# A change to a kernel

A Trainium2 kernel in Tile for eight cores. Each change is traced through the code before it is run; then its result is given, and at the end why.

## The inputs

From the reference program:

~~~python
kernel_name = 'mk_flamingo_gated_d1_seqx_r4_1fc376'
~~~

The reference program's inputs, by name, type and shape, before any split over the cores:

~~~text
x: bfloat16 [16, 128, 1024]
ctx_4096: bfloat16 [16, 128, 1024]
mask_1x1xSxS2_ff0: bfloat16 [1, 1, 128, 128]
g_xattn: bfloat16 [1]
g_ffn: bfloat16 [1]
L0_xattn_q_proj_w: bfloat16 [4096, 1024]
L0_xattn_k_proj_w: bfloat16 [1024, 1024]
L0_xattn_v_proj_w: bfloat16 [1024, 1024]
L0_xattn_o_proj_w: bfloat16 [1024, 4096]
L0_xattn_q_norm_w: bfloat16 [128]
L0_xattn_k_norm_w: bfloat16 [128]
L0_ffn_A: bfloat16 [64, 16, 1024]
L0_ffn_B: bfloat16 [64, 1024, 16]
L0_ffn_Wr: bfloat16 [64, 1024]
~~~

## The kernel

This version passes the check below.

~~~python
from contextlib import ExitStack
from concourse import mybir
from concourse.masks import make_identity
BF = mybir.dt.bfloat16
F32 = mybir.dt.float32
ACT = mybir.ActivationFunctionType
ALU = mybir.AluOpType
X = mybir.AxisListType.X
P = 128
D = 1024
NB = 2
TOK = 256
KVH = 8
REP = 4
HD = 128
NE = 64
RANK = 16
EPS = 1e-5
def input_shard_spec():
    c = ("core_a", "core_b", "hbm")
    return {"x": (c, None, None), "ctx_4096": (c, None, None)}
def kernel(tc, ins, outs):
    nc = tc.nc
    x = ins["x"]
    ctx = ins["ctx_4096"]
    mask = ins["mask_1x1xSxS2_ff0"]
    wq = ins["L0_xattn_q_proj_w"]
    wk = ins["L0_xattn_k_proj_w"]
    wv = ins["L0_xattn_v_proj_w"]
    wo = ins["L0_xattn_o_proj_w"]
    wa = ins["L0_ffn_A"]
    wb = ins["L0_ffn_B"]
    wr = ins["L0_ffn_Wr"]
    out = outs[0]
    with ExitStack() as es:
        const = es.enter_context(tc.sbuf_pool(name="const", bufs=1))
        wk2 = es.enter_context(tc.sbuf_pool(name="wk2", bufs=2))
        wes = es.enter_context(ExitStack())
        wopool = wes.enter_context(tc.sbuf_pool(name="wopool", bufs=8))
        res = es.enter_context(ExitStack())
        wpool = res.enter_context(tc.sbuf_pool(name="wpool", bufs=4, side="right"))
        ps = es.enter_context(tc.psum_pool(name="ps", bufs=1))
        ident = const.tile([P, P], BF, name="ident")
        make_identity(nc, ident[:])
        ones = const.tile([P, 1], BF, name="ones")
        nc.vector.memset(ones[:], 1.0)
        ctxT = wk2.tile([P, 8, TOK], BF, name="ch", bufs=1)
        nc.sync.dma_start_transpose(ctxT[:], ctx[:, :, :].rearrange("b t d -> (b t) d"))
        def wchunk(src, pool=wpool):
            t = pool.tile([P, 4096], BF, name="w")
            rows, cols = src.shape
            v = t[:].rearrange("p (c r) -> p c r", r=rows)
            nc.sync.dma_start_transpose(v, src)
            return v
        wkT = [wchunk(wk[h * 512:(h + 1) * 512, :]) for h in range(2)]
        g2 = const.tile([P, 2], BF, name="g2")
        nc.gpsimd.dma_start(g2[:, 0:1], ins["g_xattn"][:].partition_broadcast(P))
        nc.gpsimd.dma_start(g2[:, 1:2], ins["g_ffn"][:].partition_broadcast(P))
        nw = const.tile([P, 2], BF, name="nw")
        nc.gpsimd.dma_start(nw[:, 0:1], ins["L0_xattn_q_norm_w"][:].rearrange("(p o) -> p o", o=1))
        nc.gpsimd.dma_start(nw[:, 1:2], ins["L0_xattn_k_norm_w"][:].rearrange("(p o) -> p o", o=1))
        xb = const.tile([P, NB, D], BF, name="xb")
        nc.gpsimd.dma_start(xb[:], x[:, :, :].rearrange("b t d -> t b d"))
        maskb = const.tile([P, P], BF, name="maskb")
        nc.gpsimd.dma_start(maskb[:], mask[:, :, :, :].rearrange("a b q k -> (a b q) k"))
        wvT = [wchunk(wv[h * 512:(h + 1) * 512, :]) for h in range(2)]
        th = const.tile([P, 2], F32, name="th")
        nc.scalar.activation(th[:], g2[:], ACT.Tanh)
        wqk = const.tile([P, 1], F32, name="wqk")
        nc.vector.tensor_tensor(wqk[:], nw[:, 0:1], nw[:, 1:2], ALU.mult)
        epsb = const.tile([P, 2], F32, name="epsb")
        nc.vector.memset(epsb[:, 0:1], EPS)
        nc.vector.memset(epsb[:, 1:2], EPS * HD)
        def rsqrt_into(dst, src, scale, eps_ap):
            nc.scalar.activation(dst, src, ACT.Ln, scale=scale, bias=eps_ap)
            nc.scalar.activation(dst, dst, ACT.Exp, scale=-0.5)
        kT = const.tile([P, NB, KVH, P], BF, name="kT")
        kn = wk2.tile([P, NB, D], BF, name="km", bufs=1)
        for h in range(2):
            for b in range(NB):
                pk = ps.tile([P, 4, HD], F32, name="acc", bufs=3)
                for i in range(8):
                    nc.tensor.matmul(pk[:].rearrange("p a b -> p (a b)"), lhsT=ctxT[:, i, b * P:(b + 1) * P],
                                     rhs=wkT[h][:, i, :], start=(i == 0), stop=(i == 7))
                sq = wk2.tile([P, 4, HD], F32, name="ksq")
                nc.scalar.activation(sq[:], pk[:], ACT.Square)
                ss = wk2.tile([P, 4], F32, name="kss")
                nc.vector.tensor_reduce(ss[:], sq[:], X, ALU.add)
                rk = wk2.tile([P, 4], F32, name="rk")
                rsqrt_into(rk[:], ss[:], 1.0 / HD, epsb[:, 0:1])
                nc.vector.tensor_tensor(
                    kn[:, b, h * 512:(h + 1) * 512].rearrange("p (a b) -> p a b", b=HD), pk[:],
                    rk[:].unsqueeze(2).to_broadcast([P, 4, HD]), ALU.mult)
        for b in range(NB):
            pt = ps.tile([P, D], BF, name="pt", bufs=1)
            for g in range(KVH):
                nc.tensor.transpose(pt[:, g * P:(g + 1) * P], kn[:, b, g * P:(g + 1) * P], ident[:])
            nc.vector.tensor_scalar(kT[:, b, :, :], pt[:].rearrange("p (g t) -> p g t", g=KVH), wqk[:], None, ALU.mult)
        v = const.tile([P, NB, D], BF, name="v")
        for h in range(2):
            for b in range(NB):
                pv = ps.tile([P, 512], F32, name="acc", bufs=3)
                for i in range(8):
                    nc.tensor.matmul(pv[:], lhsT=ctxT[:, i, b * P:(b + 1) * P], rhs=wvT[h][:, i, :],
                                     start=(i == 0), stop=(i == 7))
                nc.scalar.copy(v[:, b, h * 512:(h + 1) * 512], pv[:])
        def layernorm_T(src, dstT_b):
            st = wk2.tile([P, 2, 6], F32, name="st")
            for i in range(2):
                nc.vector.bn_stats(st[:, i, :], src[:, i * 512:(i + 1) * 512])
            mv = wk2.tile([P, 2], F32, name="mv")
            nc.vector.bn_aggr(mv[:], st[:])
            rs = wk2.tile([P, 1], F32, name="rs")
            rsqrt_into(rs[:], mv[:, 1:2], 1.0, epsb[:, 0:1])
            hn = wk2.tile([P, D], BF, name="hn")
            nc.vector.tensor_scalar(hn[:], src, mv[:, 0:1], rs[:], ALU.subtract, ALU.mult)
            pt = ps.tile([P, D], BF, name="pt", bufs=1)
            for i in range(8):
                nc.tensor.transpose(pt[:, i * P:(i + 1) * P], hn[:, i * P:(i + 1) * P], ident[:])
            nc.scalar.copy(dstT_b, pt[:].rearrange("p (i t) -> p i t", i=8))
        hT = const.tile([P, 8, TOK], BF, name="hT")
        for b in range(NB):
            layernorm_T(xb[:, b, :], hT[:, :, b * P:(b + 1) * P])
        aT = const.tile([P, KVH * REP, TOK], BF, name="aT")
        def qproj(g):
            w = wchunk(wq[g * 512:(g + 1) * 512, :])
            qT = wk2.tile([P, REP, TOK], BF, name="qT")
            q2 = wk2.tile([P, REP, TOK], BF, name="q2")
            for hp in range(2):
                pq = ps.tile([P, 2, TOK], F32, name="acc", bufs=3)
                for hh in range(2):
                    h = hp * 2 + hh
                    for i in range(8):
                        nc.tensor.matmul(pq[:, hh, :], lhsT=w[:, i, h * P:(h + 1) * P], rhs=hT[:, i, :],
                                         start=(i == 0), stop=(i == 7))
                nc.vector.tensor_copy(qT[:, hp * 2:hp * 2 + 2, :], pq[:])
                nc.scalar.activation(q2[:, hp * 2:hp * 2 + 2, :], pq[:], ACT.Square)
            pss = ps.tile([P, NB, REP], F32, name="ss", bufs=1)
            for b in range(NB):
                for h in range(REP):
                    nc.tensor.matmul(pss[:, b, h:h + 1], lhsT=q2[:, h, b * P:(b + 1) * P], rhs=ones[:],
                                     start=True, stop=True)
            rq = wk2.tile([P, NB, REP], F32, name="rq")
            rsqrt_into(rq[:], pss[:], 1.0, epsb[:, 1:2])
            return qT, rq
        def attn(g, qT, rq):
            for b in range(NB):
                sc = ps.tile([P, REP, P], F32, name="sc", bufs=2)
                for h in range(REP):
                    nc.tensor.matmul(sc[:, h, :], lhsT=qT[:, h, b * P:(b + 1) * P], rhs=kT[:, b, g, :],
                                     start=True, stop=True)
                s = wk2.tile([P, REP, P], F32, name="s")
                for h in range(REP):
                    nc.vector.scalar_tensor_tensor(s[:, h, :], sc[:, h, :], rq[:, b, h:h + 1], maskb[:],
                                                   ALU.mult, ALU.add)
                nm = wk2.tile([P, REP], F32, name="nm")
                nc.vector.tensor_reduce(nm[:], s[:], X, ALU.max, negate=True)
                e = wk2.tile([P, REP, P], BF, name="e")
                sm = wk2.tile([P, REP], F32, name="sm")
                for h in range(REP):
                    nc.scalar.activation(e[:, h, :], s[:, h, :], ACT.Exp, bias=nm[:, h:h + 1],
                                         accum_out=sm[:, h:h + 1])
                rc = wk2.tile([P, REP], F32, name="rc")
                nc.vector.reciprocal(rc[:], sm[:])
                pn = wk2.tile([P, REP, P], BF, name="pn")
                nc.vector.tensor_tensor(pn[:], e[:], rc[:].unsqueeze(2).to_broadcast([P, REP, P]), ALU.mult)
                pt = ps.tile([P, D], BF, name="pt", bufs=1)
                for h in range(REP):
                    nc.tensor.transpose(pt[:, h * P:(h + 1) * P], pn[:, h, :], ident[:])
                pT = wk2.tile([P, REP * P], BF, name="pT")
                nc.vector.tensor_copy(pT[:], pt[:, :REP * P])
                av = ps.tile([P, REP * P], F32, name="av", bufs=1)
                nc.tensor.matmul(av[:], lhsT=v[:, b, g * P:(g + 1) * P], rhs=pT[:], start=True, stop=True)
                nc.scalar.copy(aT[:, g * REP:(g + 1) * REP, b * P:(b + 1) * P],
                               av[:].rearrange("p (h t) -> p h t", h=REP))
        prev = qproj(0)
        for g in range(KVH):
            nxt = qproj(g + 1) if g + 1 < KVH else None
            attn(g, *prev)
            prev = nxt
        woT = [wchunk(wo[:, g * 512:(g + 1) * 512], wopool) for g in range(KVH)]
        waT = const.tile([P, 8, D], BF, name="waT")
        nc.sync.dma_start_transpose(waT[:], wa[:, :, :].rearrange("k r d -> (k r) d"))
        wrT = const.tile([P, 8, NE], BF, name="wrT")
        nc.sync.dma_start_transpose(wrT[:], wr[:, :])
        res.close()
        bpool = es.enter_context(tc.sbuf_pool(name="bpool", bufs=1, side="right", reuse_waits="tile"))
        bt = bpool.tile([P, 16 * D + 8], BF, name="bt")
        wbv = wb[:, :, :].rearrange("k d r -> k (d r)")
        nc.gpsimd.dma_start(bt[0::2, 8:8 + 16 * D], wbv)
        nc.gpsimd.dma_start(bt[1::2, 0:16 * D], wbv)
        x1 = const.tile([P, NB, D], F32, name="x1")
        h2T = wk2.tile([P, 8, TOK], BF, name="ch", bufs=1)
        for b in range(NB):
            po = [ps.tile([P, 512], F32, name="acc", bufs=3) for _ in range(2)]
            for c in range(KVH * REP):
                for h in range(2):
                    nc.tensor.matmul(po[h][:], lhsT=aT[:, c, b * P:(b + 1) * P],
                                     rhs=woT[c // 4][:, c % 4, h * 512:(h + 1) * 512],
                                     start=(c == 0), stop=(c == KVH * REP - 1))
            for h in range(2):
                sl = slice(h * 512, (h + 1) * 512)
                nc.vector.scalar_tensor_tensor(x1[:, b, sl], po[h][:], th[:, 0:1], xb[:, b, sl], ALU.mult, ALU.add)
            layernorm_T(x1[:, b, :], h2T[:, :, b * P:(b + 1) * P])
        mine = wk2.tile([P, NB, D], BF, name="km", bufs=1)
        for b in range(NB):
            pr = ps.tile([P, NE], F32, name="ss", bufs=1)
            for i in range(8):
                nc.tensor.matmul(pr[:], lhsT=h2T[:, i, b * P:(b + 1) * P], rhs=wrT[:, i, :], start=(i == 0), stop=(i == 7))
            s0 = wk2.tile([P, NE], F32, name="s0")
            nc.vector.tensor_copy(s0[:], pr[:])
            m1 = wk2.tile([P, 8], F32, name="m1")
            nc.vector.max(m1[:], s0[:])
            s1 = wk2.tile([P, NE], F32, name="s1")
            nc.vector.match_replace(s1[:], m1[:], s0[:], -3.0e38)
            m2 = wk2.tile([P, 8], F32, name="m2")
            nc.vector.max(m2[:], s1[:])
            s2 = wk2.tile([P, NE], F32, name="s2")
            nc.vector.match_replace(s2[:], m2[:], s1[:], -3.0e38)
            sel = wk2.tile([P, NE], F32, name="sel")
            nc.vector.tensor_tensor(sel[:], s2[:], s0[:], ALU.is_lt)
            nm1 = wk2.tile([P, 1], F32, name="nm1")
            nc.vector.tensor_scalar(nm1[:], m1[:, 0:1], -1.0, None, ALU.mult)
            eg = wk2.tile([P, NE], F32, name="eg")
            nc.scalar.activation(eg[:], s0[:], ACT.Exp, bias=nm1[:])
            gs = wk2.tile([P, NE], F32, name="gs")
            gsum = wk2.tile([P, 1], F32, name="gsum")
            nc.vector.scalar_tensor_tensor(gs[:], eg[:], 1.0, sel[:], ALU.mult, ALU.mult, accum_out=gsum[:])
            gd = wk2.tile([P, NE, 2], BF, name="gd")
            nc.vector.tensor_copy(gd[:], gs[:].unsqueeze(2).to_broadcast([P, NE, 2]))
            fs = wk2.tile([P, 1], F32, name="fs")
            nc.vector.reciprocal(fs[:], gsum[:])
            nc.vector.tensor_scalar(fs[:], fs[:], th[:, 1:2], 2.0, ALU.mult, ALU.mult)
            pg = ps.tile([P, D], BF, name="pt", bufs=1)
            nc.tensor.transpose(pg[:, 0:P], gd[:].rearrange("p k h -> p (k h)"), ident[:])
            gT = wk2.tile([P, P], BF, name="gT")
            nc.scalar.copy(gT[:], pg[:, 0:P])
            hg = wk2.tile([P, 8, P], BF, name="hg")
            for jp in range(2):
                ph = ps.tile([P, 4, P], F32, name="sc", bufs=2)
                for jj in range(4):
                    j = jp * 4 + jj
                    for i in range(8):
                        nc.tensor.matmul(ph[:, jj, :], lhsT=waT[:, i, j::8],
                                         rhs=h2T[:, i, b * P:(b + 1) * P], start=(i == 0), stop=(i == 7))
                nc.vector.tensor_tensor(hg[:, jp * 4:jp * 4 + 4, :], ph[:],
                                        gT[:].unsqueeze(1).to_broadcast([P, 4, P]), ALU.mult)
            for h in range(2):
                pb = ps.tile([P, 512], F32, name="acc", bufs=3)
                bv = bt[:, 8 + h * 512 * RANK - 0: 8 + (h + 1) * 512 * RANK].rearrange("p (d r) -> p d r", r=RANK)
                for j in range(8):
                    nc.tensor.matmul(pb[:], lhsT=hg[:, j, :], rhs=bv[:, :, j], start=(j == 0), stop=(j == 7))
                sl = slice(h * 512, (h + 1) * 512)
                nc.vector.scalar_tensor_tensor(mine[:, b, sl], pb[:], fs[:], x1[:, b, sl], ALU.mult, ALU.add)
        wes.close()
        late = es.enter_context(tc.sbuf_pool(name="late", bufs=1, reuse_waits="tile"))
        every = late.tile([P, 8, NB * D], BF, name="every")
        with tc.collective(replica_groups=[list(range(8))], shared_outs=[every[:]], sems=1) as cc:
            (recv,) = cc.sems
            inc = cc.remote_dma_broadcast_einops(every[:], mine[:].rearrange("p b d -> p (b d)"), remote_sem=recv,
                                                 repeat="R p f -> S p R f")
            cc.wait_inc(recv, inc, acquire=[every[:]])
        nc.sync.dma_start(out=out[:, :, :].rearrange("(r b) p d -> p r b d", b=NB),
                          in_=every[:].rearrange("p r (b d) -> p r b d", b=NB))
~~~

## The check

Each version is built for the chip and then run in the instruction-level simulator with its race detector on. The run must end, and the outputs must be finite and agree with the reference within bounds. A version can fail by a data race, a semaphore race, a deadlock, NaN or inf, wrong values, a read of memory that it has not written, or a refusal by the build. The simulator fills memory that was never written with NaN and refuses most reads of bytes that still belong to an earlier tile. Tile gives a tile its slot at its first write; tiles of one tag take their slots in the order in which the code first writes them, while other ready work may be reordered; a deadlock over slots is found when the kernel is built.

## Change 1, to the kernel above

~~~diff
--- before.py
+++ after.py
@@ -1,6 +1,7 @@
 from contextlib import ExitStack
 from concourse import mybir
 from concourse.masks import make_identity
+from concourse.replica_groups import get_cc_xor_peer_info
 BF = mybir.dt.bfloat16
 F32 = mybir.dt.float32
 ACT = mybir.ActivationFunctionType
@@ -32,6 +33,7 @@
     wb = ins["L0_ffn_B"]
     wr = ins["L0_ffn_Wr"]
     out = outs[0]
+    pid = nc.sync.partition_id()
     with ExitStack() as es:
         const = es.enter_context(tc.sbuf_pool(name="const", bufs=1))
         wk2 = es.enter_context(tc.sbuf_pool(name="wk2", bufs=2))
@@ -44,6 +46,12 @@
         make_identity(nc, ident[:])
         ones = const.tile([P, 1], BF, name="ones")
         nc.vector.memset(ones[:], 1.0)
+        nc.scalar.preload_act_table_set("natural_log_exp_and_others")
+        warm = const.tile([P, 512], BF, name="warm")
+        nc.vector.memset(warm[:], 0.0)
+        for i in range(9):
+            pw = ps.tile([P, 512], F32, name="acc", bufs=3)
+            nc.tensor.matmul(pw[:], lhsT=warm[:, 0:P], rhs=warm[:], start=True, stop=True)
         ctxT = wk2.tile([P, 8, TOK], BF, name="ch", bufs=1)
         nc.sync.dma_start_transpose(ctxT[:], ctx[:, :, :].rearrange("b t d -> (b t) d"))
         def wchunk(src, pool=wpool):
@@ -52,7 +60,7 @@
             v = t[:].rearrange("p (c r) -> p c r", r=rows)
             nc.sync.dma_start_transpose(v, src)
             return v
-        wkT = [wchunk(wk[h * 512:(h + 1) * 512, :]) for h in range(2)]
+        wkT = [wchunk(wk[h * 512:(h + 1) * 512, :], wopool) for h in range(2)]
         g2 = const.tile([P, 2], BF, name="g2")
         nc.gpsimd.dma_start(g2[:, 0:1], ins["g_xattn"][:].partition_broadcast(P))
         nc.gpsimd.dma_start(g2[:, 1:2], ins["g_ffn"][:].partition_broadcast(P))
@@ -63,9 +71,26 @@
         nc.gpsimd.dma_start(xb[:], x[:, :, :].rearrange("b t d -> t b d"))
         maskb = const.tile([P, P], BF, name="maskb")
         nc.gpsimd.dma_start(maskb[:], mask[:, :, :, :].rearrange("a b q k -> (a b q) k"))
-        wvT = [wchunk(wv[h * 512:(h + 1) * 512, :]) for h in range(2)]
+        wvT = [wchunk(wv[h * 512:(h + 1) * 512, :], wopool) for h in range(2)]
+        wqT = [wchunk(wq[g * 512:(g + 1) * 512, :]) for g in range(4)]
+        woT = [wchunk(wo[:, g * 512:(g + 1) * 512], wopool) for g in range(2)]
+        waT = const.tile([P, 8, D], BF, name="waT")
+        wrT = const.tile([P, 8, NE], BF, name="wrT")
+        def more_loads(g):
+            if g + 4 < KVH:
+                wqT.append(wchunk(wq[(g + 4) * 512:(g + 5) * 512, :]))
+                for o in {0: (2, 3, 4), 1: (5, 6, 7)}.get(g, ()):
+                    woT.append(wchunk(wo[:, o * 512:(o + 1) * 512], wopool))
+                if g == 2:
+                    nc.sync.dma_start_transpose(waT[:], wa[:, :, :].rearrange("k r d -> (k r) d"))
+                if g == 3:
+                    nc.sync.dma_start_transpose(wrT[:], wr[:, :])
         th = const.tile([P, 2], F32, name="th")
-        nc.scalar.activation(th[:], g2[:], ACT.Tanh)
+        nc.vector.tensor_scalar(th[:], g2[:], 20.0, -20.0, ALU.min, ALU.max)
+        nc.scalar.activation(th[:], th[:], ACT.Exp, scale=2.0)
+        nc.vector.tensor_scalar(th[:], th[:], 1.0, None, ALU.add)
+        nc.vector.reciprocal(th[:], th[:])
+        nc.vector.tensor_scalar(th[:], th[:], -2.0, 1.0, ALU.mult, ALU.add)
         wqk = const.tile([P, 1], F32, name="wqk")
         nc.vector.tensor_tensor(wqk[:], nw[:, 0:1], nw[:, 1:2], ALU.mult)
         epsb = const.tile([P, 2], F32, name="epsb")
@@ -123,7 +148,7 @@
             layernorm_T(xb[:, b, :], hT[:, :, b * P:(b + 1) * P])
         aT = const.tile([P, KVH * REP, TOK], BF, name="aT")
         def qproj(g):
-            w = wchunk(wq[g * 512:(g + 1) * 512, :])
+            w = wqT[g]
             qT = wk2.tile([P, REP, TOK], BF, name="qT")
             q2 = wk2.tile([P, REP, TOK], BF, name="q2")
             for hp in range(2):
@@ -175,14 +200,10 @@
                                av[:].rearrange("p (h t) -> p h t", h=REP))
         prev = qproj(0)
         for g in range(KVH):
+            more_loads(g)
             nxt = qproj(g + 1) if g + 1 < KVH else None
             attn(g, *prev)
             prev = nxt
-        woT = [wchunk(wo[:, g * 512:(g + 1) * 512], wopool) for g in range(KVH)]
-        waT = const.tile([P, 8, D], BF, name="waT")
-        nc.sync.dma_start_transpose(waT[:], wa[:, :, :].rearrange("k r d -> (k r) d"))
-        wrT = const.tile([P, 8, NE], BF, name="wrT")
-        nc.sync.dma_start_transpose(wrT[:], wr[:, :])
         res.close()
         bpool = es.enter_context(tc.sbuf_pool(name="bpool", bufs=1, side="right", reuse_waits="tile"))
         bt = bpool.tile([P, 16 * D + 8], BF, name="bt")
@@ -202,8 +223,12 @@
                 sl = slice(h * 512, (h + 1) * 512)
                 nc.vector.scalar_tensor_tensor(x1[:, b, sl], po[h][:], th[:, 0:1], xb[:, b, sl], ALU.mult, ALU.add)
             layernorm_T(x1[:, b, :], h2T[:, :, b * P:(b + 1) * P])
+        wes.close()
+        late = es.enter_context(tc.sbuf_pool(name="late", bufs=1, reuse_waits="tile"))
+        every = [late.tile([P, 8, 512], BF, name=f"every{k}") for k in range(4)]
         mine = wk2.tile([P, NB, D], BF, name="km", bufs=1)
-        for b in range(NB):
+        cc = es.enter_context(tc.collective(replica_groups=[list(range(8))], shared_outs=[e[:] for e in every], sems=4))
+        def ffn_a(b):
             pr = ps.tile([P, NE], F32, name="ss", bufs=1)
             for i in range(8):
                 nc.tensor.matmul(pr[:], lhsT=h2T[:, i, b * P:(b + 1) * P], rhs=wrT[:, i, :], start=(i == 0), stop=(i == 7))
@@ -231,11 +256,7 @@
             fs = wk2.tile([P, 1], F32, name="fs")
             nc.vector.reciprocal(fs[:], gsum[:])
             nc.vector.tensor_scalar(fs[:], fs[:], th[:, 1:2], 2.0, ALU.mult, ALU.mult)
-            pg = ps.tile([P, D], BF, name="pt", bufs=1)
-            nc.tensor.transpose(pg[:, 0:P], gd[:].rearrange("p k h -> p (k h)"), ident[:])
-            gT = wk2.tile([P, P], BF, name="gT")
-            nc.scalar.copy(gT[:], pg[:, 0:P])
-            hg = wk2.tile([P, 8, P], BF, name="hg")
+            phs = []
             for jp in range(2):
                 ph = ps.tile([P, 4, P], F32, name="sc", bufs=2)
                 for jj in range(4):
@@ -243,22 +264,40 @@
                     for i in range(8):
                         nc.tensor.matmul(ph[:, jj, :], lhsT=waT[:, i, j::8],
                                          rhs=h2T[:, i, b * P:(b + 1) * P], start=(i == 0), stop=(i == 7))
-                nc.vector.tensor_tensor(hg[:, jp * 4:jp * 4 + 4, :], ph[:],
+                phs.append(ph)
+            pg = ps.tile([P, D], BF, name="pt", bufs=1)
+            nc.tensor.transpose(pg[:, 0:P], gd[:].rearrange("p k h -> p (k h)"), ident[:])
+            gT = wk2.tile([P, P], BF, name="gT")
+            nc.scalar.copy(gT[:], pg[:, 0:P])
+            hg = wk2.tile([P, 8, P], BF, name="hg")
+            for jp in range(2):
+                nc.vector.tensor_tensor(hg[:, jp * 4:jp * 4 + 4, :], phs[jp][:],
                                         gT[:].unsqueeze(1).to_broadcast([P, 4, P]), ALU.mult)
+            return hg, fs
+        def ffn_b(b, h, hg, fs):
+            pb = ps.tile([P, 512], F32, name="acc", bufs=3)
+            bv = bt[:, 8 + h * 512 * RANK: 8 + (h + 1) * 512 * RANK].rearrange("p (d r) -> p d r", r=RANK)
+            for j in range(8):
+                nc.tensor.matmul(pb[:], lhsT=hg[:, j, :], rhs=bv[:, :, j], start=(j == 0), stop=(j == 7))
+            sl = slice(h * 512, (h + 1) * 512)
+            nc.vector.scalar_tensor_tensor(mine[:, b, sl], pb[:], fs[:], x1[:, b, sl], ALU.mult, ALU.add)
+            k = b * 2 + h
+            for arm in tc.SwitchCoreId([mybir.EngineType.Pool], n=512):
+                base = arm.logical - arm.logical % 8
+                peers = [get_cc_xor_peer_info(base + r, r, node_id_4=arm.node_id_4) for r in range(1, 8)]
+                r = arm.logical % 8
+                if r:
+                    to = peers[r - 1]
+                    cc.remote_dma(every[k][:, r, :], mine[:, b, sl], remote_sem=cc.sems[k], pid=to.peer_pid,
+                                  routing_id=to.peer_routing_id, dma_engine_mask=to.peer_dma_mask)
+                else:
+                    cc.wait_entry_barrier(synchronizes=[e[:] for e in every])
+                    cc.wait_inc(cc.sems[k], sum(bin(q.peer_dma_mask).count("1") for q in peers), acquire=[every[k][:]])
+            ov = out[:, :, :].rearrange("(r b) p d -> p r b d", b=NB)
+            nc.sync.dma_start(out=ov[:, 0, b, sl], in_=mine[:, b, sl], cond=(pid == 0))
+            nc.sync.dma_start(out=ov[:, 1:8, b, sl], in_=every[k][:, 1:8, :], cond=(pid == 0))
+        f0 = ffn_a(0)
+        f1 = ffn_a(1)
+        for b, f in ((0, f0), (1, f1)):
             for h in range(2):
-                pb = ps.tile([P, 512], F32, name="acc", bufs=3)
-                bv = bt[:, 8 + h * 512 * RANK - 0: 8 + (h + 1) * 512 * RANK].rearrange("p (d r) -> p d r", r=RANK)
-                for j in range(8):
-                    nc.tensor.matmul(pb[:], lhsT=hg[:, j, :], rhs=bv[:, :, j], start=(j == 0), stop=(j == 7))
-                sl = slice(h * 512, (h + 1) * 512)
-                nc.vector.scalar_tensor_tensor(mine[:, b, sl], pb[:], fs[:], x1[:, b, sl], ALU.mult, ALU.add)
-        wes.close()
-        late = es.enter_context(tc.sbuf_pool(name="late", bufs=1, reuse_waits="tile"))
-        every = late.tile([P, 8, NB * D], BF, name="every")
-        with tc.collective(replica_groups=[list(range(8))], shared_outs=[every[:]], sems=1) as cc:
-            (recv,) = cc.sems
-            inc = cc.remote_dma_broadcast_einops(every[:], mine[:].rearrange("p b d -> p (b d)"), remote_sem=recv,
-                                                 repeat="R p f -> S p R f")
-            cc.wait_inc(recv, inc, acquire=[every[:]])
-        nc.sync.dma_start(out=out[:, :, :].rearrange("(r b) p d -> p r b d", b=NB),
-                          in_=every[:].rearrange("p r (b d) -> p r b d", b=NB))
+                ffn_b(b, h, *f)
~~~

### Trace

**Step 1. The hunks in order.**
- Import of `get_cc_xor_peer_info`, and `pid = nc.sync.partition_id()` on the sync engine.
- `preload_act_table_set`; `warm` (1 KiB per partition); nine dummy matmuls through tag `acc` (3 banks).
- `wkT` and `wvT` move from `wpool` to `wopool` (8 slots of 8 KiB).
- `wqT[0..3]` preload into `wpool` (4 slots). `woT[0..1]` load early, and `more_loads(g)` brings the rest plus `waT` and `wrT`.
- `th` is built from Exp instead of Tanh.
- `qproj` takes `wqT[g]`; the late weight loads vanish.
- `wes.close()` and `late` move ahead of the FFN; `every` becomes four tiles of 8 KiB; the collective has four semaphores.
- `ffn_a` keeps two `sc` banks in `phs`; `ffn_b` computes one quarter, sends it to one core and stores it under `cond=(pid == 0)`.

**Step 2. Warm-up.** `nc.vector.memset(warm[:], 0.0)` writes all 512 columns before the matmuls read them. Each output is [128, 512] fp32, exactly one 2 KiB bank. Tiles 0, 1, 2 take the three `acc` slots, tile 3 reuses slot 0, and tile 8 uses slot 2. Only TensorE touches them, and the Trainium skill's TensorE page says matmuls complete in program order. The first `pk` has `start=(i == 0)`, so no warm-up value is added to it.

**Step 3. The wopool ring.** Twelve tiles pass through eight slots. First writes run in the order wk0, wk1, wv0, wv1, wo0, wo1 (slots 0 to 5). At g=0, wo2 and wo3 take 6 and 7, and wo4 takes slot 0 from wk0. At g=1, wo5, wo6, wo7 take slots 1, 2, 3 from wk1, wv0, wv1. Could wo4 wait on something behind it? Its release needs the K-projection matmuls, which need `ctxT` and wk0, both issued earlier on the sync queue. The V projections likewise precede `more_loads(1)`. No cycle forms.

**Step 4. The wpool ring.** `wqT[0..3]` fill slots 0 to 3. `prev = qproj(0)` precedes `more_loads(0)`, so `wqT[4]` waits only for qproj(0). At g=1, `wqT[5]` waits for qproj(1), issued at g=0. At g=3, `wqT[7]` waits for qproj(3), issued at g=2. The first use of `wqT[4]` is qproj(4) at g=3, long after its append at g=0; `wqT[7]` is used at g=6. For g from 4 the guard `g + 4 < KVH` is false. All eight `woT` entries exist in index order by g=1, `waT` is written at g=2 and `wrT` at g=3.

**Step 5. Space.** Growth is `warm`, 1 KiB. The large tiles give about 59 KiB in `const`, about 43 KiB in `wk2`, 64 KiB in `wopool` and 32 KiB in `wpool`, near 198 KiB. That is about 10 KiB under the usable 208 KiB. `bpool` (32,784 bytes) replaces `wpool`, and the four `every` tiles (32 KiB) fit where `wopool` stood.

**Step 6. Tanh.** `th` becomes exp(2x), then 1/(exp(2x)+1), then 1 - 2/(exp(2x)+1), which is tanh(x). The clamp at 20 gives exp(40), about 2.4e17, finite in fp32. At -20 the value is -1. Every operand is SBUF fp32 except `g2`, bf16 as input, which VectorE accepts. The in-place chain crosses engines through tracked tile accesses.

**Step 7. FFN PSUM and tags.** The banks are `acc` 3, `pt` 1, `ss` 1, `sc` 2, `av` 1, eight in all. In `ffn_a(0)` both `ph` tiles are held, and then the transpose and `gT` come. Both are released by the two `tensor_tensor` calls into `hg`, ahead of `ffn_a(1)`'s first `ph`. `pg` needs only `gd`, which does not depend on `ph`. Groups inside a `ph` bank run one after another, so a later `start` clears only bits of finished groups. `hg` and `fs` have two slots, and f0 and f1 are exactly two live tiles; there is no third.

**Step 8. Early close of `wopool`.** `every` now lies over `woT` bytes, while peers may finish at other times. Can a remote write land on core 0 while its o-projection still reads? Locally, `reuse_waits="tile"` orders the new tiles after those readers. Remotely, `shared_outs=[e[:] for e in every]` names all four to the collective's entry handshake. Core 0 calls `cc.wait_entry_barrier(synchronizes=...)` in its arm. That `remote_dma` waits for that handshake on the sender is builder code not printed; the declared outputs are the line that bears on it.

**Step 9. The sends.** With base 0, core r takes `peers[r - 1]`, the info for `(base + r, r)`, whose XOR target is core 0. It writes `every[k][:, r, :]`, [128, 512], from `mine[:, b, sl]` of the same shape. For r=1, r=4 and r=7 the rows are 1, 4 and 7, disjoint. k runs 0, 1, 2, 3 as b*2+h, each with its own semaphore, so no increment of one quarter can meet another's wait. Core 0 waits for the sum of mask bits over seven peers, one per engine named to each sender. Whether the remote increment equals that count is decided in unseen code, but both sides use the same `peer_dma_mask`.

**Step 10. Could the Pool arms hang?** Core 0's Pool waits for arrivals on `sems[0]`. The senders wait for core 0's ready signal and for their own `mine`. VectorE, TensorE and sync on core 0 need no later Pool work for the FFN, since the `bt` loads were issued earlier on Pool. The entry barrier is called four times; the repeat names `every[0]` while the first store may be reading it, which at most adds a wait on that store. That store needs only the first arm and `pid`. No loop closes.

**Step 11. Transposes against remote traffic.** The debugging page warns of crossbar transposes in flight with remote writes in a cycle. Only `wrT`, the last transpose, could still be in flight near the ready signals. Payloads run from seven cores to core 0, and `mine` depends on routing matmuls that read `wrT` on the sender. On core 0 `wrT` might in principle still be landing; Tile serializes transposes against remote-DMA sends, and the payloads make no cycle of cores.

**Step 12. The stores.** `ov[:, 0, b, sl]` is [128, 512] from `mine`; `ov[:, 1:8, b, sl]` is [128, 7, 512] from `every[k][:, 1:8, :]`. Row 0 of `every` is never written and never read. On core 0 the read follows `acquire=[every[k][:]]`. On other cores the rows stay unwritten, and the condition suppresses the read. Those cores leave `out` unwritten, where all eight filled it before. Whether the check reads each core's copy is not in the printed lines.

**Step 13. Weighing.** No fault follows from the printed code. The riskiest new access is the remote write into `every` over former `woT` bytes, closed by `shared_outs` with `reuse_waits="tile"`. What remains open is the unseen handshake and increment count, and the output being stored by core 0 alone. The forecast is a pass, with an unwritten output on the other cores, or a refusal around the switch arms, as the main alternatives.

Verdict before the run: it passes the check (chance of passing: 69 in 100).

### Result

The version passed the check.

## Why change 1 passed

A near version read memory that it had not written, or went out of bounds:

~~~text
concourse.bass_interp.WorkerFailure: Worker process crashed during simulation: 5 (exit code 1), 7 (exit code 1), 8 (exit code 1)
Worker 5 raised RuntimeError: Attempt to read data for sbuf tensor every0_1494 (id: 211) accessed memory that's potentially conflicting with
- w_413 (line 57, id: 60)
(The other workers' errors are in this exception's `raised`, and on stderr.)
~~~

From that version to this one:

~~~diff
--- before.py
+++ after.py
@@ -34,4 +34,5 @@
     wr = ins["L0_ffn_Wr"]
     out = outs[0]
+    pid = nc.sync.partition_id()
     with ExitStack() as es:
         const = es.enter_context(tc.sbuf_pool(name="const", bufs=1))
@@ -294,6 +295,6 @@
                     cc.wait_inc(cc.sems[k], sum(bin(q.peer_dma_mask).count("1") for q in peers), acquire=[every[k][:]])
             ov = out[:, :, :].rearrange("(r b) p d -> p r b d", b=NB)
-            nc.sync.dma_start(out=ov[:, 0, b, sl], in_=mine[:, b, sl])
-            nc.sync.dma_start(out=ov[:, 1:8, b, sl], in_=every[k][:, 1:8, :])
+            nc.sync.dma_start(out=ov[:, 0, b, sl], in_=mine[:, b, sl], cond=(pid == 0))
+            nc.sync.dma_start(out=ov[:, 1:8, b, sl], in_=every[k][:, 1:8, :], cond=(pid == 0))
         f0 = ffn_a(0)
         f1 = ffn_a(1)
~~~

It could most easily have broken at the store of `every[k][:, 1:8, :]`. Each arm with `r` nonzero writes `every[k][:, r, :]` on core 0 only, so on cores 1 to 7 no one fills these tiles, which lie where `wopool` stood. A core that reads them reads bytes left by an earlier tile.

The near version stored without a condition. Worker 5 refused its read of `every0_1494` because the bytes potentially conflict with `w_413`, a weight tile from `wchunk`; workers 7 and 8 also crashed, their errors not shown. The only difference is `pid = nc.sync.partition_id()` and `cond=(pid == 0)` on both stores. The condition limits the read to the core that received the data. The rule, that most reads of bytes still belonging to an earlier tile are refused, is the checker's; the message shows it for this read.

On core 0, `cc.wait_inc(cc.sems[k], ..., acquire=[every[k][:]])` makes that store wait for the announced count. The other arms announce none; the join pads them, so they do not hang. `remote_sem=cc.sems[k]` keeps the quarters' counts apart. The pass also shows that output stored by core 0 alone satisfies this check.

On a chip. No chip run of this version is shown, and a pass in the simulator leaves that open.

The trace in hindsight. The forecast was right, and step 12 decided it: "On other cores the rows stay unwritten, and the condition suppresses the read."

Step 10 is loose in "Core 0's Pool waits for arrivals on `sems[0]`": the default `cc.wait_inc` itself executes nothing and holds no engine; core 0's later accesses to the acquired `every[k]` wait, and the next arm's `cc.wait_entry_barrier`, which names `every[0]`, is one of them. Its conclusion of no hang stands.

Recounted and holding: twelve tiles in eight `wopool` slots, eight PSUM banks, 32,784 bytes for `bt`.

Steps 8 and 9 rested on unprinted builder code for the handshake and the increment count, and step 12 left open which copies the check reads; the pass settles these for the simulator. Step 13 ranked the remote write riskiest, while the near version broke at the store's read.

To carry over. When an all-cores broadcast becomes sends to one core, check on every other core whether any later instruction still reads the receive buffer, and that a condition or arm confines that read to the receiver.
